# A change to a kernel

A Trainium2 kernel in raw Bass. Each change is traced through the code before it is run; then its result is given, and at the end why.

## The inputs

The reference program's inputs, by name, type and shape:

~~~text
L0_attn_x: float32 [4, 1024, 128]
L0_attn_in_proj_w: float32 [644, 128]
L0_attn_conv_w: float32 [384, 4]
L0_attn_conv_b: float32 [384]
L0_attn_dt_bias: float32 [4]
L0_attn_lambda_base: float32 [4, 32]
L0_attn_theta_base: float32 [4, 32]
L0_attn_theta_w1: float32 [128, 48]
L0_attn_theta_w2: float32 [48, 128]
L0_attn_viscosity_eta: float32 [4, 32]
L0_attn_D: float32 [4]
L0_attn_norm_w: float32 [256]
L0_attn_out_proj_w: float32 [128, 256]
L0_ffn_W_up: float32 [64, 1024]
L0_ffn_A_up: float32 [64, 64, 32]
L0_ffn_B_up: float32 [64, 64, 32]
L0_ffn_scale_up: float32 [1]
L0_ffn_bias_up: float32 [4096]
L0_ffn_W_down: float32 [64, 4096]
L0_ffn_A_down: float32 [64, 32, 64]
L0_ffn_B_down: float32 [64, 32, 64]
L0_ffn_scale_down: float32 [1]
L0_ffn_bias_down: float32 [1024]
~~~

## The kernel

This version passes the check below. Parts that the changes do not touch are left out, as marked.

~~~python
import math
from contextlib import ExitStack
import numpy as np
import concourse.bass as bass
from concourse import mybir
FP32 = mybir.dt.float32
I32 = mybir.dt.int32
U32 = mybir.dt.uint32
ALU = mybir.AluOpType
ACT = mybir.ActivationFunctionType
AX = mybir.AxisListType
P = 128
BATCH, LENGTH, DM = 4, 1024, 128
DI = 256
HEADS, HD = 4, 64
NK = 32
LORA = 48
TAPS = 4
CHUNK = 64
SEG = 512
NSEG = BATCH * LENGTH // SEG
TILES = SEG // P
NC = SEG // CHUNK
MID = CHUNK // 2 - 1
LIMIT = 30.0
EPS = 1e-5
TWO_PI_HI = 6.28125
TWO_PI_LO = 2 * math.pi - 6.28125
ROUND = 12582912.0
PI_SAFE = 3.1415925
E = 64
D1 = D2 = 32
F1 = F2 = 64
TOK = SEG * DM // (D1 * D2)
RPT = D1 * D2 // DM
GRP = 8
UNIT = GRP // 2
NG = TOK // GRP
NU = TOK // UNIT
NW = 2 * DI + 2 * 2 * NK + HEADS
C_Z, C_X, C_BC, C_DT = 0, DI, 2 * DI, 2 * DI + 4 * NK
def block_kernel(nc, x, w_in, conv_w, conv_b, dt_bias, lam_base, th_base, th_w1, th_w2, eta, d_skip,
# ... lines 43 to 45 left out
    with ctx:
        def sb(name, shape, dt=FP32):
            return ctx.enter_context(nc.sbuf_tensor(name, shape, dt))
        def sem(name):
            return ctx.enter_context(nc.semaphore(name))
        ident = sb("ident", [P, P])
        ones = sb("ones", [P, P])
        causal = sb("causal", [P, P])
# ... lines 54 to 61 left out
        win = sb("win", [P, NW])
        w1 = sb("w1", [P, LORA])
        w2 = sb("w2", [LORA, P])
        wout = sb("wout", [P, 2, DM])
        wup = sb("wup", [P, RPT, E])
        cw = sb("cw", [P, 3, TAPS])
        cb = sb("cb", [P, 3])
        dtb = sb("dtb", [P, HEADS])
        lamb = sb("lamb", [P, 1])
        thb = sb("thb", [P, 1])
        etas = sb("etas", [P, 1])
        dsk = sb("dsk", [P, 2])
        nw = sb("nw", [P, 2])
        flags = sb("flags", [P, NSEG])
        tab = sb("tab", [P, E, F1])
        wdn = sb("wdn", [P, F2 // 2, E])
        bias_u = sb("bias_u", [F1, F2])
        bias_d = sb("bias_d", [D1, D2])
        scale_u = sb("scale_u", [F1, 1])
        scale_d = sb("scale_d", [D1, 1])
        xin = sb("xin", [P, TILES, DM])
        x1 = sb("x1", [P, TILES, DM])
        xn = sb("xn", [P, TILES, DM])
        xnT = sb("xnT", [P, SEG])
        xpre = sb("xpre", [P, 3, TAPS - 1 + SEG])
# ... lines 87 to 95 left out
        phi = sb("phi", [P, NC + 1])
# ... lines 97 to 101 left out
        state = sb("state", [P, 2, HD])
# ... lines 103 to 114 left out
        xp = sb("xp", [P, 2, GRP, 2, D2])
        t1 = sb("t1", [P, 2, UNIT, 2, F1])
        hpre = sb("hpre", [F1, 2, GRP, F2])
        hh = sb("hh", [P, TOK, F2 // 2])
        hs = sb("hs", [P, 2, GRP, 2, F2])
        t2 = sb("t2", [P, 2, GRP, 2, D1])
        arena = sb("arena", [P, 33 * SEG + 12 * NC + SEG])
        at = [0]
        def carve(words):
            at[0] += words
            return arena[:, at[0] - words:at[0]]
        BLK = 3 * NC + 2 * SEG
        st = carve(4 * BLK).rearrange("p (a n) -> p a n", a=2)
        cbr = carve(4 * SEG).rearrange("p (a n) -> p a n", a=4)
        k2 = carve(2 * SEG).rearrange("p (a n) -> p a n", a=2)
# ... lines 130 to 145 left out
        kk = carve(SEG)
        at[0] = late
        xd = carve(2 * SEG).rearrange("p (a c n) -> p a c n", a=2, c=TILES)
        bt = carve(2 * SEG).rearrange("p (a c n) -> p a c n", a=2, c=TILES)
        gs = carve(4 * SEG).rearrange("p (a h c n) -> p a h c n", a=2, h=2, n=P)
        vv = carve(2 * SEG).rearrange("p (a c n) -> p a c n", a=2, n=HD)
        gg = carve(2 * SEG).rearrange("p (a n) -> p a n", a=2)
        gq = carve(2 * SEG).rearrange("p (a n) -> p a n", a=2)
        at[0] = late + 4 * SEG
        gen_st = carve(4 * SEG).rearrange("p (a n) -> p a n", a=4)
        gen_w = carve(SEG)
        gen_p = carve(SEG)
        at[0] = late + 12 * SEG
        gen_y = carve(2 * SEG).rearrange("p (a n) -> p a n", a=2)
        ss = sb("ss", [P, 2, NC, 2 * HD])
        ec = sb("ec", [P, 2 * (BLK + SEG)])
        gen_src = sb("gen_src", [P, 2, SEG])
        bank = [ctx.enter_context(nc.psum_tensor(f"bank{n}", [P, 512], FP32)) for n in range(8)]
        names = ("weights zeros consts selfs x_in var1 rstd1 xn1 xnT_ps xnT w1_ps dt_ps xbc_ps z_ps tails lora th_ps "
                 "softneg softexp soft1p softln dt_tok dtr_ps xpre_in conv xc zsilu x_tr rep_bc dtheta thsq "
                 "viol_in ok_ps okd angle sincos expd ecs stacked cbq q1 q2 k2r bt_ps g_ps btc xds u_ps gsm "
                 "states y_ps gated gsq o_ps rmsin rms x1r var2 rstd2 xn2 x2T_ps x2T lg_ps diff pexp probs "
                 "row_ps rows_in scr xi_in xr_in xp_in xrb t1_ps t1_in h_ps hpre_in h_in lgd_ps drow_ps dpexp ddiff dprobs drows_in hs_in t2_ps "
                 "t2_in y2_ps out_sb stored dv fv pl plc sum2 flag gen_src_in gen_dma gen_sel gen_x_ps gen_prod gen_y_ps gen_done gen_steps gen_loop gen_add passed").split()
        s = {n: sem("s_" + n) for n in names}
        block = ctx.enter_context(nc.Block())
        class Steps:
            def __init__(self, eng, sem_, i, per):
                self.eng, self.sem, self.i, self.per, self.n = eng, sem_, i, per, 0
            def __call__(self, ins):
                ins.then_inc(self.sem, 1)
                self.n += 1
                self.eng.wait_ge(self.sem, self.i * self.per + self.n)
            def done(self):
                assert self.n == self.per, (self.n, self.per)
        def apart(eng):
            eng.sem_inc(s["passed"], 1)
        class General:
            def __init__(self, eng, name):
                self.eng = eng
                self.runs = eng.alloc_register(f"{name}_general_runs")
                self.flag = eng.alloc_register(f"{name}_factored")
                eng.reg_mov(self.runs, 0)
            def read_flag(self, i):
                self.eng.wait_ge(s["flag"], i + 1)
                apart(self.eng)
                self.eng.reg_load(self.flag, oki[0:1, 0:1])
            def taken(self):
                return self.eng.If_eq(self.flag, 0)
            def before(self):
                return self.eng.snap(self.runs, min_val=0, max_val=NSEG)
            def count(self):
                self.eng.reg_add(self.runs, self.runs, 1)
        PAIRS = ((0, 0), (0, 1), (1, 0), (1, 1))
        def update(q, c):
            at_ = (q * TILES + c // 2) * HD
            return bank[(3, 0)[c % 2]][:, at_:at_ + HD]
        def passes(eng, one_pass):
            one_pass(0, True, False)
            with eng.Fori(1, NSEG) as i:
                one_pass(i, True, True)
            one_pass(NSEG, False, True)
        @block.sync
        def _(sp):
            for dst, src in ((win, w_in), (w1, th_w1), (w2, th_w2), (wup, w_up), (cw, conv_w), (cb, conv_b),
                             (dtb, dt_bias), (lamb, lam_base), (thb, th_base), (etas, eta), (dsk, d_skip),
                             (nw, norm_w), (wout, w_out), (flags, seg_flags), (bias_u, bias_up),
                             (bias_d, bias_down), (scale_u, scale_up), (scale_d, scale_down)):
                sp.dma_start(dst[:], src).then_inc(s["weights"], 16)
            sp.dma_start(xin[:], x[0:SEG, :].rearrange("(c p) d -> p c d", p=P)).then_inc(s["x_in"], 16)
            sp.dma_start(tab[0:D1], a_up).then_inc(s["weights"], 16)
            sp.dma_start(tab[D1:2 * D1], b_up).then_inc(s["weights"], 16)
            sp.dma_start(tab[F1:2 * F1, :, 0:D1], a_down).then_inc(s["weights"], 16)
            sp.dma_start(tab[F1:2 * F1, :, D1:2 * D1], b_down).then_inc(s["weights"], 16)
            sp.dma_start(wdn[0:F1], w_down[:, 0:F2 // 2]).then_inc(s["weights"], 16)
            sp.dma_start(wdn[F1:2 * F1], w_down[:, F2 // 2:]).then_inc(s["weights"], 16)
            general = General(sp, "sp")
            def ssm(i):
                sp.wait_ge(s["xc"], i * 3 + 3)
                for h in range(2):
                    for a, (first, second) in enumerate(((0, 0), (NK, NK), (2 * NK, 3 * NK), (3 * NK, 2 * NK))):
                        for r, src in ((0, first), (NK, second)):
                            to = h * 2 * NK + r
                            sp.dma_start(cbr[to:to + NK, a, :], cv[src:src + NK, 2, :]).then_inc(s["rep_bc"], 16)
                sp.wait_ge(s["ecs"], i + 1)
                sp.wait_ge(s["sum2"], i + 1)
                for q, h in PAIRS:
                    src, to = (2 * q + h) * NK, h * 2 * NK
                    sp.dma_start(st[to:to + NK, q], ec[src:src + NK, 0:2 * BLK]).then_inc(s["stacked"], 16)
                    sp.dma_start(st[to + NK:to + 2 * NK, q].rearrange("p (b n) -> p b n", b=2),
                                 ec[src:src + NK, :].rearrange("p (b n) -> p b n", b=2)[:, :, 0:BLK])\
                        .then_inc(s["stacked"], 16)
                general.read_flag(i)
                with general.taken():
                    n = general.before()
                    sp.wait_ge(s["gen_src_in"], n + 1)
                    for q in range(2):
                        if q == 1:
                            sp.wait_ge(s["gen_done"], n * 2 + 1)
                        for h in range(2):
                            for r in range(2):
                                src, to = (2 * q + h) * NK, h * 2 * NK + r * NK
                                for a, array in enumerate((gen_src[:, 0], cs, sn, gen_src[:, 1])):
                                    sp.dma_start(gen_st[to:to + NK, a], array[src:src + NK, :])\
                                        .then_inc(s["gen_dma"], 16)
                    general.count()
                here = i * SEG
                sp.wait_ge(s["x1r"], i * TILES + TILES)
                sp.dma_start(x1_scratch[bass.ds(here, SEG), :].rearrange("(c p) d -> p c d", p=P), x1[:])\
                    .then_inc(s["scr"], 16)
                sp.dma_start(xin[:], x[bass.ds(here + SEG, SEG), :].rearrange("(c p) d -> p c d", p=P))\
                    .then_inc(s["x_in"], 16)
                sp.wait_ge(s["xn2"], i * TILES + TILES)
                sp.dma_start(x2_scratch[bass.ds(here, SEG), :].rearrange("(c p) d -> p c d", p=P), xn[:])\
                    .then_inc(s["scr"], 16)
            def result(j):
                sp.wait_ge(s["out_sb"], j * NG + NG)
                sp.dma_start(out[bass.ds(j * SEG, SEG), :].rearrange("(n r) (q j) -> (r q) n j", r=RPT, j=D2),
                             xir[0:D1]).then_inc(s["stored"], 16)
                sp.wait_ge(s["stored"], j * 16 + 16)
            def tokens(i):
                here = i * SEG
                sp.wait_ge(s["scr"], i * 32 + 32)
                sp.dma_start(xir[D1:2 * D1], x2_scratch[bass.ds(here, SEG), :]
                             .rearrange("(n r) (q j) -> (r q) n j", r=RPT, j=D2)).then_inc(s["xi_in"], 16)
                sp.dma_start(xir[0:D1], x1_scratch[bass.ds(here, SEG), :]
                             .rearrange("(n r) (q j) -> (r q) n j", r=RPT, j=D2)).then_inc(s["xr_in"], 16)
            def one_pass(i, ssm_part, ffn_part):
                if ssm_part:
                    ssm(i)
                if ffn_part:
                    result(i - 1)
                if ssm_part:
                    tokens(i)
            passes(sp, one_pass)
            sp.wait_ge(s["stored"], 16 * NSEG)
            sp.wait_ge(s["x_in"], 16 * (NSEG + 1))
            sp.wait_ge(s["scr"], 32 * NSEG)
        @block.gpsimd
        def _(pool):
            for whole in (arena, ec, xp, t1, hs, t2, ss, causal):
                nc.gpsimd.memset(whole[:], 0.0).then_inc(s["consts"], 1)
            nc.gpsimd.memset(ones[:], 1.0).then_inc(s["consts"], 1)
            nc.gpsimd.memset(ident[:], 0.0).then_inc(s["consts"], 1)
            nc.gpsimd.memset(pick[:], 0.0).then_inc(s["consts"], 1)
            nc.gpsimd.memset(keep[:], 1.0).then_inc(s["consts"], 1)
            nc.gpsimd.memset(im_sign[:], 1.0).then_inc(s["consts"], 1)
            nc.gpsimd.memset(neg_sign[:], -1.0).then_inc(s["consts"], 1)
            nc.gpsimd.memset(re_row[:], 1.0).then_inc(s["consts"], 1)
            nc.gpsimd.memset(im_row[:], 0.0).then_inc(s["consts"], 1)
            nc.gpsimd.memset(minus_half[:], -0.5).then_inc(s["consts"], 1)
            nc.gpsimd.memset(half_pi[:], math.pi / 2).then_inc(s["consts"], 1)
            nc.gpsimd.memset(xpre[:], 0.0).then_inc(s["consts"], 1)
            nc.gpsimd.memset(phi[:], 0.0).then_inc(s["consts"], 1)
            nc.gpsimd.memset(state[:], 0.0).then_inc(s["consts"], 1)
            pool.wait_ge(s["consts"], 21)
            def shaped(ins):
                made[0] += 1
                ins.then_inc(s["selfs"], 1)
                pool.wait_ge(s["selfs"], made[0])
            made = [0]
            shaped(nc.gpsimd.affine_select(out=ident[:], in_=ident[:], compare_op=ALU.not_equal, fill=1.0, base=0,
                                           pattern=[[-1, P]], channel_multiplier=1))
            for h in range(2):
                half = slice(h * CHUNK, h * CHUNK + CHUNK)
                shaped(nc.gpsimd.memset(causal[half, half], 1.0))
                shaped(nc.gpsimd.affine_select(out=causal[half, half], in_=causal[half, half], compare_op=ALU.is_ge,
                                               fill=0.0, base=0, pattern=[[1, CHUNK]], channel_multiplier=-1))
                for column, value in ((im_sign, -1.0), (neg_sign, 1.0), (re_row, 0.0), (im_row, 1.0)):
                    shaped(nc.gpsimd.memset(column[h * CHUNK + NK:h * CHUNK + 2 * NK], value))
                shaped(nc.gpsimd.memset(pick[half, CHUNK + h * CHUNK:CHUNK + h * CHUNK + 1], 1.0))
            shaped(nc.gpsimd.memset(keep[:].rearrange("p (c n) -> p c n", n=CHUNK)[:, :, 0:1], 0.0))
            G = nc.gpsimd
            def alone(ins, sem_, value):
                ins.then_inc(sem_, 1)
                pool.wait_ge(sem_, value)
            def turned_queries(i):
                step = Steps(pool, s["plc"], i, 6)
                pool.wait_ge(s["rep_bc"], i * 256 + 256)
                apart(pool)
                step(G.tensor_scalar(tmp_p[:], cbr[:, 3], neg_sign[:, 0:1], None, ALU.mult))
                step(G.tensor_tensor(cbq[:, 0], cbr[:, 2], cbr[:, 0], ALU.mult))
                step(G.tensor_tensor(cbq[:, 1], tmp_p[:], cbr[:, 0], ALU.mult))
                step(G.tensor_tensor(tmp_p[:], tmp_p[:], cbr[:, 1], ALU.mult))
                step(G.tensor_tensor(cbq[:, 0], cbq[:, 0], tmp_p[:], ALU.add))
                step(G.tensor_tensor(tmp_p[:], cbr[:, 2], cbr[:, 1], ALU.mult))
                alone(G.tensor_tensor(cbq[:, 1], cbq[:, 1], tmp_p[:], ALU.subtract), s["cbq"], i + 1)
                step.done()
            def second_cos(i):
                pool.wait_ge(s["sincos"], i * 2 + 2)
                pool.wait_ge(s["expd"], i * 4 + 2)
                apart(pool)
                alone(G.tensor_tensor(ec[:, BLK + 2 * SEG:BLK + 3 * SEG], em, cs, ALU.mult), s["sum2"], i + 1)
            def first_deviation(i):
                pool.wait_ge(s["var1"], i + 1)
                alone(G.tensor_tensor(rstd[:], mv[:, :, 1], minus_half[:], ALU.pow), s["rstd1"], i + 1)
            def theta_squared(i):
                pool.wait_ge(s["dtheta"], i + 1)
                alone(G.tensor_tensor(rr[:, :], th[:, :], th[:, :], ALU.mult), s["thsq"], i + 1)
            def root_mean_square(i):
                pool.wait_ge(s["rmsin"], i + 1)
                alone(G.tensor_tensor(rstd[:], mv[:, :, 0], minus_half[:], ALU.pow), s["rms"], i + 1)
            def second_deviation(i):
                step = Steps(pool, s["pl"], i, 1)
                pool.wait_ge(s["var2"], i + 1)
                apart(pool)
                step(G.tensor_copy(rstd[:], mv[:, :, 1]))
                alone(G.tensor_tensor(rstd[:], rstd[:], minus_half[:], ALU.pow), s["rstd2"], i + 1)
                step.done()
            def weighted(j, groups):
                for g in groups:
                    if g == 0:
                        pool.wait_ge(s["xi_in"], j * 16 + 16)
                        pool.wait_ge(s["rows_in"], j * 2 + 2)
                        apart(pool)
                    if g >= 2:
                        pool.wait_ge(s["t1_ps"], j * NU + 2 * (g - 1))
                    n = slice(g * GRP, (g + 1) * GRP)
                    alone(G.tensor_tensor(xp[0:D1, g % 2], xir[D1:2 * D1, n].unsqueeze(2).to_broadcast([D1, GRP, 2, D2]),
                                          pb[D1:2 * D1, 0, n].unsqueeze(3).to_broadcast([D1, GRP, 2, D2]), ALU.mult),
                          s["xp_in"], j * NG + g + 1)
            def weighted_hidden(j, groups):
                for g in groups:
                    if g == 0:
                        pool.wait_ge(s["drows_in"], j * 2 + 2)
                        apart(pool)
                    if g >= 2:
                        pool.wait_ge(s["t2_ps"], j * NG + g - 1)
                    n = slice(g * GRP, (g + 1) * GRP)
                    for half in range(2):
                        f = slice(half * (F2 // 2), (half + 1) * (F2 // 2))
                        rows = slice(half * F1, (half + 1) * F1)
                        alone(G.tensor_tensor(hs[F1:2 * F1, g % 2, :, :, f],
                                              hh[rows, n].unsqueeze(2).to_broadcast([F1, GRP, 2, F2 // 2]),
                                              pb[rows, 1, n].unsqueeze(3).to_broadcast([F1, GRP, 2, F2 // 2]),
                                              ALU.mult), s["hs_in"], j * 2 * NG + 2 * g + half + 1)
            def residual(j):
                pool.wait_ge(s["xr_in"], j * 16 + 16)
                apart(pool)
                alone(G.tensor_tensor(xir[0:D1], xir[0:D1], bias_d[:, :].unsqueeze(1).to_broadcast([D1, TOK, D2]),
                                      ALU.add), s["xrb"], j + 1)
            def one_pass(i, ssm_part, ffn_part):
                j = i - 1
                if ssm_part:
                    first_deviation(i)
                if ffn_part:
                    weighted(j, (0, 1, 2, 3, 4))
                if ssm_part:
                    theta_squared(i)
                if ffn_part:
                    weighted(j, (5, 6, 7))
                if ssm_part:
                    turned_queries(i)
                    second_cos(i)
                if ffn_part:
                    residual(j)
                    weighted_hidden(j, (0, 1, 2, 3, 4, 5, 6, 7))
                if ssm_part:
                    root_mean_square(i)
                    second_deviation(i)
            passes(pool, one_pass)
        @block.scalar
        def _(act):
            act.wait_ge(s["consts"], 21)
            act.wait_ge(s["selfs"], 16)
            A = nc.scalar
            def turned_rows(i):
                act.wait_ge(s["xnT_ps"], i + 1)
                A.activation(xnT[:], bank[0][:], ACT.Copy).then_inc(s["xnT"], 1)
            def lora(i):
                act.wait_ge(s["w1_ps"], i + 1)
                A.activation(lo[0:LORA, :], bank[1][0:LORA, :], ACT.Tanh).then_inc(s["lora"], 1)
            def before_conv(i, a):
                act.wait_ge(s["tails"], i + 1)
                act.wait_ge(s["xbc_ps"], i * 3 + a + 1)
                A.activation(xpre[:, a, TAPS - 1:], bank[(3, 0, 1)[a]][:], ACT.Copy).then_inc(s["xpre_in"], 1)
            def gate(i, a):
                act.wait_ge(s["z_ps"], i * 2 + a + 1)
                A.activation(zs[:, a, :], bank[(3, 0)[a]][:], ACT.Silu).then_inc(s["zsilu"], 1)
            def soft_exp(i):
                act.wait_ge(s["softneg"], i + 1)
                A.activation(dts[:, 2, :], dts[:, 1, :], ACT.Exp).then_inc(s["softexp"], 1)
            def soft_ln(i):
                act.wait_ge(s["soft1p"], i + 1)
                A.activation(dts[:, 4, :], dts[:, 3, :], ACT.Ln).then_inc(s["softln"], 1)
            def conv_silu(i, a):
                act.wait_ge(s["conv"], i * 3 + a + 1)
                A.activation(cv[:, a, :], cv[:, a, :], ACT.Silu).then_inc(s["xc"], 1)
            def sines(i):
                act.wait_ge(s["angle"], i * 2 + 2)
                A.activation(sn[:, :], ang[:, :], ACT.Sin).then_inc(s["sincos"], 1)
                A.activation(cs[:, :], kk[:, :], ACT.Sin, bias=half_pi[:, 0:1]).then_inc(s["sincos"], 1)
            def exponentials(i):
                act.wait_ge(s["okd"], i + 1)
                A.activation(ep[:, :], dd[:, :], ACT.Exp).then_inc(s["expd"], 1)
                A.activation(em[:, :], dm[:, :], ACT.Exp).then_inc(s["expd"], 1)
                A.activation(ec[:, 0:3 * NC], fsm[:, :, :].rearrange("p a c -> p (a c)"), ACT.Exp)\
                    .then_inc(s["expd"], 1)
                A.activation(gen_src[:, 0, :], nl[:, :], ACT.Exp).then_inc(s["expd"], 1)
            def end_keys(i, q):
                act.wait_ge(s["bt_ps"], i * 2 + q + 1)
                A.activation(bt[:, q].rearrange("p c n -> p (c n)"), bank[1 + q][:], ACT.Copy).then_inc(s["btc"], 1)
            def squares(i, q):
                act.wait_ge(s["gated"], i * 2 + q + 1)
                A.activation(gq[:, q, :], gg[:, q, :], ACT.Square).then_inc(s["gsq"], 1)
            def second_norm(i):
                act.wait_ge(s["x2T_ps"], i + 1)
                A.activation(xnT[:], bank[2][:], ACT.Copy).then_inc(s["x2T"], 1)
            def up_probs(i):
                act.wait_ge(s["diff"], i + 1)
                A.activation(pr[:, 1:2], pr[:, 0:1], ACT.Exp).then_inc(s["pexp"], 1)
            def up(j, units):
                for u in units:
                    act.wait_ge(s["t1_ps"], j * NU + u + 1)
                    if u >= 2:
                        act.wait_ge(s["h_ps"], j * NU + u - 1)
                    A.activation(t1[D1:2 * D1, u % 2].rearrange("p n k f -> p (n k f)"), bank[4 + u % 2][0:D2, :],
                                 ACT.Copy).then_inc(s["t1_in"], 1)
            def gelu(j, groups):
                for g in groups:
                    act.wait_ge(s["hpre_in"], j * NG + g + 1)
                    for half in range(2):
                        f = slice(half * (F2 // 2), (half + 1) * (F2 // 2))
                        A.activation(hh[half * F1:(half + 1) * F1, g * GRP:(g + 1) * GRP], hpre[:, g % 2, :, f],
                                     ACT.Gelu).then_inc(s["h_in"], 1)
            def down_probs(j):
                act.wait_ge(s["ddiff"], j + 1)
                A.activation(pr[:, 1:2], pr[:, 0:1], ACT.Exp).then_inc(s["dpexp"], 1)
            def down(j, groups):
                for g in groups:
                    act.wait_ge(s["t2_ps"], j * NG + g + 1)
                    if g >= 2:
                        act.wait_ge(s["y2_ps"], j * NG + g - 1)
                    A.activation(t2[F1:2 * F1, g % 2].rearrange("p n k f -> p (n k f)"), bank[4 + g % 2][0:F2, :],
                                 ACT.Copy).then_inc(s["t2_in"], 1)
            def one_pass(i, ssm_part, ffn_part):
                j = i - 1
                if ssm_part:
                    turned_rows(i)
                    lora(i)
                    before_conv(i, 0)
                    before_conv(i, 1)
                    before_conv(i, 2)
                    gate(i, 0)
                    gate(i, 1)
                if ffn_part:
                    up(j, (0, 1))
                if ssm_part:
                    soft_exp(i)
                    soft_ln(i)
                if ffn_part:
                    up(j, (2, 3))
                if ssm_part:
                    conv_silu(i, 0)
                if ffn_part:
                    up(j, (4, 5))
                if ssm_part:
                    conv_silu(i, 1)
                if ffn_part:
                    up(j, (6, 7))
                if ssm_part:
                    conv_silu(i, 2)
                if ffn_part:
                    gelu(j, (0, 1))
                    up(j, (8, 9))
                    gelu(j, (2,))
                    up(j, (10, 11))
                if ssm_part:
                    sines(i)
                    exponentials(i)
                if ffn_part:
                    gelu(j, (3, 4))
                    up(j, (12, 13))
                    gelu(j, (5,))
                    up(j, (14, 15))
                    gelu(j, (6, 7))
                    down_probs(j)
                    down(j, (0, 1))
                if ssm_part:
                    end_keys(i, 0)
                    end_keys(i, 1)
                if ffn_part:
                    down(j, (2, 3, 4))
                if ssm_part:
                    squares(i, 0)
                    squares(i, 1)
                if ffn_part:
                    down(j, (5, 6))
                if ssm_part:
                    second_norm(i)
                if ffn_part:
                    down(j, (7,))
                if ssm_part:
                    up_probs(i)
            passes(act, one_pass)
        @block.vector
        def _(dve):
            dve.wait_ge(s["weights"], 16 * 24)
            dve.wait_ge(s["consts"], 21)
            dve.wait_ge(s["selfs"], 16)
            V = nc.vector
            for q in range(2):
                V.tensor_scalar(wout[:, q], wout[:, q], nw[:, q:q + 1], None, ALU.mult).then_inc(s["weights"], 1)
            def top2(step, i, layer, logits, ps):
                diff, pexp, probs, row_ps, rows_in = (s[n] for n in (
                    ("diff", "pexp", "probs", "row_ps", "rows_in"),
                    ("ddiff", "dpexp", "dprobs", "drow_ps", "drows_in"))[layer])
                step(V.tensor_copy(lg[:], logits))
                apart(dve)
                step(V.max(top[:], lg[:]))
                apart(dve)
                step(V.max_index(topi[:], top[:], lg[:]))
                step(V.tensor_scalar(pr[:, 6:8], topi[:, 0:2], float(F1), None, ALU.mult))
                V.tensor_tensor(pr[:, 0:1], top[:, 1:2], top[:, 0:1], ALU.subtract).then_inc(diff, 1)
                dve.wait_ge(pexp, i + 1)
                step(V.tensor_scalar(pr[:, 2:3], pr[:, 1:2], 1.0, None, ALU.add))
                step(V.reciprocal(pr[:, 4:5], pr[:, 2:3]))
                V.tensor_tensor(pr[:, 5:6], pr[:, 4:5], pr[:, 1:2], ALU.mult).then_inc(probs, 1)
                dve.wait_ge(row_ps, i + 1)
                V.tensor_copy(offs[:, layer].rearrange("p n k -> p k n"),
                              ps[0:1, 128:128 + 2 * TOK].rearrange("p (k n) -> p k n", k=2)).then_inc(rows_in, 1)
                V.tensor_copy(pb[:, layer].rearrange("p n k -> p k n"),
                              ps[:, 256:256 + 2 * TOK].rearrange("p (k n) -> p k n", k=2)).then_inc(rows_in, 1)
            def reduce_angle(step, ang_, k_):
                step(V.tensor_scalar(k_, ang_, 1 / (2 * math.pi), ROUND, ALU.mult, ALU.add))
                step(V.tensor_scalar(k_, k_, ROUND, None, ALU.subtract))
                step(V.scalar_tensor_tensor(ang_, k_, -TWO_PI_HI, ang_, ALU.mult, ALU.add))
                step(V.scalar_tensor_tensor(ang_, k_, -TWO_PI_LO, ang_, ALU.mult, ALU.add))
            def layernorm_stats(step, src, name, i):
                for c in range(TILES):
                    ins = V.bn_stats(stats[:, c], src[:, c])
                    if c < TILES - 1:
                        ins.then_inc(s["dv"], 1)
# ... lines 579 to 581 left out
                for c in range(TILES):
                    apart(dve)
                    step(V.bn_aggr(mv[:, c], stats[:, c]))
                V.tensor_scalar(mv[:, :, 1], mv[:, :, 1], EPS, None, ALU.add).then_inc(s[name], 1)
            general = General(dve, "dve")
            def first_norm(step, i, first):
                dve.wait_ge(s["x_in"], i * 16 + 16)
                V.tensor_scalar(xpre[:, :, 0:TAPS - 1], xpre[:, :, SEG:], flags[:, bass.ds(i, 1)], None, ALU.mult)\
                    .then_inc(s["tails"], 1)
                layernorm_stats(step, xin, "var1", i)
                dve.wait_ge(s["rstd1"], i + 1)
                if not first:
                    dve.wait_ge(s["scr"], i * 32)
                for c in range(TILES):
                    V.tensor_scalar(xn[:, c], xin[:, c], mv[:, c, 0:1], rstd[:, c:c + 1], ALU.subtract, ALU.mult)\
                        .then_inc(s["xn1"], 1)
            def softplus(step, i):
                dve.wait_ge(s["dt_ps"], i + 1)
                step(V.tensor_tensor(dts[:, 0].rearrange("p (c h) -> p c h", h=HEADS),
                                     bank[2][:, 0:TILES * HEADS].rearrange("p (c h) -> p c h", h=HEADS),
                                     dtb[:, :].unsqueeze(1).to_broadcast([P, TILES, HEADS]), ALU.add))
                V.scalar_tensor_tensor(dts[:, 1], dts[:, 0], -1.0, dts[:, 0], ALU.mult, ALU.min).then_inc(s["softneg"], 1)
            def softplus_log(step, i):
                dve.wait_ge(s["softexp"], i + 1)
                V.tensor_scalar(dts[:, 3], dts[:, 2], 1.0, None, ALU.add).then_inc(s["soft1p"], 1)
                dve.wait_ge(s["soft1p"], i + 1)
                step(V.tensor_scalar(dts[:, 5], dts[:, 3], -1.0, None, ALU.add))
# ... lines 609 to 613 left out
            def softplus_end(step, i):
                dve.wait_ge(s["softln"], i + 1)
                step(V.tensor_tensor(dts[:, 6], dts[:, 6], dts[:, 4], ALU.mult))
                step(V.tensor_tensor(dts[:, 6], dts[:, 6], dts[:, 5], ALU.add))
                step(V.tensor_scalar(dts[:, 0], dts[:, 0], 0.0, None, ALU.max))
                V.tensor_tensor(dtx[:], dts[:, 6].unsqueeze(2).to_broadcast([P, TILES * HEADS, NK]),
                                dts[:, 0].unsqueeze(2).to_broadcast([P, TILES * HEADS, NK]), ALU.add)\
                    .then_inc(s["dt_tok"], 1)
# ... lines 622 to 631 left out
            def decays(step, i):
                dve.wait_ge(s["th_ps"], i + 1)
                step(V.tensor_scalar(th[:, :], bank[1][:], thb[:, 0:1], math.pi / 2, ALU.add, ALU.min))
                V.tensor_scalar(th[:, :], th[:, :], -math.pi / 2, None, ALU.max).then_inc(s["dtheta"], 1)
                dve.wait_ge(s["dtheta"], i + 1)
                dve.wait_ge(s["dtr_ps"], i + 1)
# ... lines 638 to 647 left out
                step(V.tensor_reduce(viol[:, 0:1], dd[:, :], AX.X, ALU.max, apply_absolute_value=True))
                V.tensor_scalar(viol[:, 1:2], viol[:, 0:1], LIMIT, None, ALU.is_le).then_inc(s["viol_in"], 1)
            def phases(step, i):
                step(V.tensor_scalar(phi[:, 0:1], phi[:, NC:NC + 1], flags[:, bass.ds(i, 1)], None, ALU.mult))
# ... lines 652 to 687 left out
            def scaled_x(i, q):
                dve.wait_ge(s["x_tr"], i * 2 + q + 1)
                V.tensor_tensor(xd[:, q].rearrange("p c (h n) -> p c h n", h=2),
                                bank[(3, 0)[q]][:].rearrange("p (c h n) -> p c h n", c=TILES, h=2),
                                dtx[:].rearrange("p (c h) k -> p c h k", h=HEADS)[:, :, 2 * q:2 * q + 2, 0:1]
                                .to_broadcast([P, TILES, 2, HD]), ALU.mult).then_inc(s["xds"], 1)
# ... lines 694 to 729 left out
            def ends(step, i):
                b_re = cbr[:, 0].rearrange("p (c n) -> p c n", n=CHUNK)[:, :, CHUNK - 1]
                step(V.tensor_scalar(bend[:], b_re, im_sign[:, 0:1], None, ALU.mult))
                for q in range(2):
                    step(V.tensor_scalar(state[:, q], state[:, q], flags[:, bass.ds(i, 1)], None, ALU.mult))
            def chunked(a):
                return a.rearrange("p (c n) -> p c n", n=CHUNK)
# ... lines 737 to 755 left out
            def masked(i, q):
                for h in range(2):
                    dve.wait_ge(s["g_ps"], i * 4 + 2 * q + h + 1)
                    V.tensor_tensor(gs[:, q, h], bank[((3, 0), (1, 2))[q][h]][:].rearrange("p (c n) -> p c n", n=P),
                                    causal_ok[:, :].unsqueeze(1).to_broadcast([P, TILES, P]), ALU.mult)\
                        .then_inc(s["gsm"], 1)
# ... lines 762 to 807 left out
            def residual(i):
                dve.wait_ge(s["o_ps"], i + 1)
                V.tensor_scalar(mv[:, :, 0], bank[3][:, 0:TILES], 1.0 / DI, EPS, ALU.mult, ALU.add)\
                    .then_inc(s["rmsin"], 1)
                dve.wait_ge(s["rms"], i + 1)
                for c in range(TILES):
                    V.scalar_tensor_tensor(x1[:, c], bank[0][:, c * DM:(c + 1) * DM], rstd[:, c:c + 1], xin[:, c],
                                           ALU.mult, ALU.add).then_inc(s["x1r"], 1)
            def second_norm(step, i):
                dve.wait_ge(s["x1r"], i * TILES + TILES)
                layernorm_stats(step, x1, "var2", i)
                dve.wait_ge(s["rstd2"], i + 1)
                for c in range(TILES):
                    V.tensor_scalar(xn[:, c], x1[:, c], mv[:, c, 0:1], rstd[:, c:c + 1], ALU.subtract, ALU.mult)\
                        .then_inc(s["xn2"], 1)
            def stacked(i):
                dve.wait_ge(s["rep_bc"], i * 256 + 256)
                dve.wait_ge(s["cbq"], i + 1)
                apart(dve)
                dve.wait_ge(s["stacked"], i * 128 + 128)
                apart(dve)
            def up_router(step, i):
                dve.wait_ge(s["lg_ps"], i + 1)
                top2(step, i, 0, bank[3][0:TOK, 0:E], bank[1])
                step.done()
# ... lines 833 to 840 left out
            def down_router(j):
                step = Steps(dve, s["fv"], j, 6)
                dve.wait_ge(s["lgd_ps"], j + 1)
                top2(step, j, 1, bank[6][0:TOK, 0:E], bank[7])
                step.done()
            def results(j, groups):
                for g in groups:
                    if g == 0:
                        dve.wait_ge(s["xrb"], j + 1)
                        apart(dve)
                    dve.wait_ge(s["y2_ps"], j * NG + g + 1)
                    xr = xir[0:D1, g * GRP:(g + 1) * GRP]
                    V.scalar_tensor_tensor(xr, bank[6 + g % 2][0:D1, 0:GRP * D2].rearrange("p (n j) -> p n j", j=D2),
                                           scale_d[:, 0:1], xr, ALU.mult, ALU.add).then_inc(s["out_sb"], 1)
            def one_pass(i, ssm_part, ffn_part):
                j = i - 1
# ... lines 857 to 909 left out
                    gated(step, i, 0)
                    gated(step, i, 1)
                if ffn_part:
                    results(j, (3, 4))
                if ssm_part:
                    residual(i)
                    second_norm(step, i)
                if ffn_part:
                    results(j, (5, 6, 7))
                if ssm_part:
                    up_router(step, i)
            passes(dve, one_pass)
        @block.tensor
        def _(pe):
            T = nc.tensor
            NG = TOK // GRP
            def mm(o, l, r, start=True, stop=True):
                return T.matmul(o, l, r, start=start, stop=stop)
            pe.wait_ge(s["weights"], 16 * 24 + 2)
            pe.wait_ge(s["selfs"], 16)
            general = General(pe, "pe")
            where = [[pe.alloc_register(f"table_{set_}_{n}") for n in range(2 * GRP)] for set_ in range(2)]
            table = tab[:].rearrange("p e f -> p (e f)")
            table_b = tab[:, :, :].rearrange("p e f -> p (e f)")[:, D1:]
            def find(layer, g):
                at_ = g * 2 * GRP
                pe.reg_load(where[g % 2], offs[:, layer].rearrange("p n k -> p (n k)")[:, at_:at_ + 2 * GRP])
            def offset(n, k):
                return pe.snap(where[(n // GRP) % 2][2 * (n % GRP) + k], min_val=0, max_val=(E - 1) * F1)
            def transposes(src, dst):
                for c in range(TILES):
                    ins = T.transpose(dst[:, c * P:(c + 1) * P], src[:, c * P:(c + 1) * P], ident[:])
                return ins
            def rows(ps):
                apart(pe)
                for k in range(2):
                    mm(ps[0:1, 128 + k * TOK:128 + (k + 1) * TOK], pr[:, 6 + k:7 + k], ident[0:TOK, 0:TOK])
                for k in range(2):
                    ins = mm(ps[:, 256 + k * TOK:256 + (k + 1) * TOK],
                             pr[:, 4 + k:5 + k].to_broadcast([TOK, P]), ident[0:TOK, 0:TOK])
                return ins
            def first_norm(i):
                pe.wait_ge(s["xn1"], i * TILES + TILES)
                transposes(xn[:].rearrange("p c d -> p (c d)"), bank[0]).then_inc(s["xnT_ps"], 1)
            def projections(i):
                pe.wait_ge(s["xnT"], i + 1)
                mm(bank[1][0:LORA, :], w1[:], xnT[:]).then_inc(s["w1_ps"], 1)
                for c in range(TILES):
                    ins = mm(bank[2][:, c * HEADS:(c + 1) * HEADS], xnT[:, c * P:(c + 1) * P], win[:, C_DT:C_DT + HEADS])
                ins.then_inc(s["dt_ps"], 1)
                mm(bank[3][:], win[:, C_X:C_X + P], xnT[:]).then_inc(s["xbc_ps"], 1)
                mm(bank[0][:], win[:, C_X + P:C_X + 2 * P], xnT[:]).then_inc(s["xbc_ps"], 1)
            def more_projections(i):
                pe.wait_ge(s["lora"], i + 1)
                mm(bank[1][:], win[:, C_BC:C_BC + P], xnT[:]).then_inc(s["xbc_ps"], 1)
                for a, b in enumerate((3, 0)):
                    pe.wait_ge(s["xpre_in"], i * 3 + a + 1)
                    mm(bank[b][:], win[:, C_Z + a * P:C_Z + (a + 1) * P], xnT[:]).then_inc(s["z_ps"], 1)
            def theta(i):
                pe.wait_ge(s["xpre_in"], i * 3 + 3)
                mm(bank[1][:], w2[:], lo[0:LORA, :]).then_inc(s["th_ps"], 1)
            def dt_rows(i):
                pe.wait_ge(s["dt_tok"], i + 1)
                transposes(dtx[:].rearrange("p a k -> p (a k)"), bank[2]).then_inc(s["dtr_ps"], 1)
            def x_turned(i, q):
                pe.wait_ge(s["zsilu"], i * 2 + q + 1)
                pe.wait_ge(s["xc"], i * 3 + q + 1)
                transposes(cv[:, q], bank[(3, 0)[q]]).then_inc(s["x_tr"], 1)
            def all_within(i):
                pe.wait_ge(s["viol_in"], i + 1)
                mm(bank[1][:, 64:65], ones[:], viol[:, 1:2]).then_inc(s["ok_ps"], 1)
# ... lines 981 to 992 left out
            def end_keys(i, q):
                pe.wait_ge(s["k2r"], i * 2 + q + 1)
                transposes(k2[:, q], bank[1 + q]).then_inc(s["bt_ps"], 1)
# ... lines 996 to 1023 left out
            def outputs(i, q):
# ... lines 1025 to 1028 left out
                for c in range(TILES):
# ... lines 1030 to 1032 left out
                    for par in range(2):
                        cols = slice((2 * c + par) * CHUNK, (2 * c + par + 1) * CHUNK)
                        ins = mm(bank[1 + q][:, cols], ss[:, q, 2 * c + par], c2[:, q, cols], False, par == 1)
                ins.then_inc(s["y_ps"], 1)
            def projected(i):
# ... lines 1038 to 1042 left out
                for c in range(TILES):
                    rows_ = slice(c * P, (c + 1) * P)
                    for q in range(2):
                        ins = mm(bank[0][:, c * DM:(c + 1) * DM], gg[:, q, rows_], wout[:, q], q == 0, q == 1)
                ins.then_inc(s["o_ps"], 1)
            def second_norm(i):
                pe.wait_ge(s["xn2"], i * TILES + TILES)
                transposes(xn[:].rearrange("p c d -> p (c d)"), bank[2]).then_inc(s["x2T_ps"], 1)
            def up_router(i):
                pe.wait_ge(s["x2T"], i + 1)
                xt = xnT[:].rearrange("p (n r) -> p r n", r=RPT)
                for r in range(RPT):
                    ins = mm(bank[3][0:TOK, 0:E], xt[:, r], wup[:, r], r == 0, r == RPT - 1)
                ins.then_inc(s["lg_ps"], 1)
            def up_rows(i):
                pe.wait_ge(s["probs"], i + 1)
                rows(bank[1]).then_inc(s["row_ps"], 1)
            def up_second(j, u):
                g = u // 2
                pe.wait_ge(s["t1_in"], j * NU + u + 1)
                if u % 2 == 0 and g >= 2:
                    pe.wait_ge(s["hpre_in"], j * NG + g - 1)
                for n in range(UNIT):
                    col = ((u % 2) * UNIT + n) * F2
                    for k in range(2):
                        ins = mm(bank[6 + g % 2][0:F1, col:col + F2], t1[:, u % 2, n, k],
                                 table[:, bass.ds(offset(u * UNIT + n, k), F2)], k == 0, k == 1)
                ins.then_inc(s["h_ps"], 1)
            def up(j, units):
                for u in units:
                    if u == 0:
                        pe.wait_ge(s["rows_in"], j * 2 + 2)
                        apart(pe)
                    if u % 2 == 0:
                        find(0, u // 2)
                    pe.wait_ge(s["xp_in"], j * NG + u // 2 + 1)
                    if u >= 2:
                        pe.wait_ge(s["t1_in"], j * NU + u - 1)
                    apart(pe)
                    for n in range(UNIT):
                        for k in range(2):
                            col = (2 * n + k) * F1
                            ins = mm(bank[4 + u % 2][0:D2, col:col + F1], xp[:, (u // 2) % 2, (u % 2) * UNIT + n, k],
                                     table[:, bass.ds(offset(u * UNIT + n, k), F1)])
                    ins.then_inc(s["t1_ps"], 1)
                    if u >= 1:
                        up_second(j, u - 1)
                    if u == NU - 1:
                        up_second(j, u)
            def down_router(j):
                pe.wait_ge(s["h_in"], j * 2 * NG + 2 * NG)
                for f in range(F2 // 2):
                    ins = mm(bank[6][0:TOK, 0:E], hh[:, :, f], wdn[:, f], f == 0, f == F2 // 2 - 1)
                ins.then_inc(s["lgd_ps"], 1)
            def down_rows(j):
                pe.wait_ge(s["dprobs"], j + 1)
                rows(bank[7]).then_inc(s["drow_ps"], 1)
            def down_second(j, g):
# ... lines 1101 to 1103 left out
                for n in range(GRP):
                    for k in range(2):
                        ins = mm(bank[6 + g % 2][0:D1, n * D2:(n + 1) * D2], t2[:, g % 2, n, k],
                                 table_b[:, bass.ds(offset(g * GRP + n, k), D2)], k == 0, k == 1)
                ins.then_inc(s["y2_ps"], 1)
# ... lines 1109 to 1128 left out
            def one_pass(i, ssm_part, ffn_part):
                j = i - 1
                if ssm_part:
                    first_norm(i)
                    projections(i)
                    more_projections(i)
                if ffn_part:
                    up(j, (0, 1))
                if ssm_part:
                    theta(i)
                if ffn_part:
                    up(j, (2, 3))
                if ssm_part:
                    dt_rows(i)
                if ffn_part:
                    up(j, (4, 5, 6, 7))
                if ssm_part:
                    x_turned(i, 0)
                    x_turned(i, 1)
                if ffn_part:
                    up(j, (8, 9))
                if ssm_part:
                    all_within(i)
                if ffn_part:
                    up(j, (10, 11, 12, 13, 14, 15))
                    down_router(j)
                    down_rows(j)
                if ssm_part:
                    general_path(i)
                if ffn_part:
                    down(j, (0, 1))
                if ssm_part:
                    end_keys(i, 0)
                    end_keys(i, 1)
                    scores(i, 0)
                    scores(i, 1)
                if ffn_part:
                    down(j, (2, 3))
                if ssm_part:
                    updates(i)
                if ffn_part:
                    down(j, (4,))
                if ssm_part:
                    outputs(i, 0)
                    outputs(i, 1)
                if ffn_part:
                    down(j, (5,))
                if ssm_part:
                    projected(i)
                if ffn_part:
                    down(j, (6,))
                if ssm_part:
                    second_norm(i)
                if ffn_part:
                    down(j, (7,))
                if ssm_part:
                    up_router(i)
                    up_rows(i)
            passes(pe, one_pass)
DVE_STEPS = 119
_ORDER = ["L0_attn_x", "w_in", "conv_w", "conv_b", "dt_bias", "lam_base", "th_base", "th_w1", "th_w2", "eta", "d_skip",
# ... lines 1190 to 1199 left out
    def col(a, n=P):
        return np.repeat(a.reshape(1, -1), n, 0)
# ... lines 1202 to 1229 left out
def kernel(**inputs):
# ... lines 1231 to 1235 left out
    for name in _ORDER:
        a = np.ascontiguousarray(laid[name])
        arrays[f"in_{name}"] = a
        args.append(nc.dram_tensor(f"in_{name}", a.shape, mybir.dt.from_np(a.dtype), kind="ExternalInput").ap())
    args.append(nc.dram_tensor("out_0", (BATCH * LENGTH, DM), FP32, kind="ExternalOutput").ap())
    for name in ("x1_scratch", "x2_scratch"):
        args.append(nc.dram_tensor(name, (BATCH * LENGTH, DM), FP32, kind="Internal").ap())
# ... lines 1243 to 1246 left out
~~~

## The check

Each version is built for the chip and then run in the instruction-level simulator with its race detector on. The run must end, and the outputs must be finite and agree with the reference within bounds. A version can fail by a data race, a semaphore race, a deadlock, NaN or inf, wrong values, a read of memory that it has not written, or a refusal by the build. The simulator fills memory that was never written with NaN and refuses most reads of bytes that still belong to an earlier tile.

## Change 1, to the kernel above

~~~diff
--- before.py
+++ after.py
@@ -161,7 +161,7 @@
         ec = sb("ec", [P, 2 * (BLK + SEG)])
         gen_src = sb("gen_src", [P, 2, SEG])
         bank = [ctx.enter_context(nc.psum_tensor(f"bank{n}", [P, 512], FP32)) for n in range(8)]
-        names = ("weights zeros consts selfs x_in var1 rstd1 xn1 xnT_ps xnT w1_ps dt_ps xbc_ps z_ps tails lora th_ps "
+        names = ("weights tables scaled zeros consts selfs x_in var1 rstd1 xn1 xnT_ps xnT w1_ps dt_ps xbc_ps z_ps tails lora th_ps "
                  "softneg softexp soft1p softln dt_tok dtr_ps xpre_in conv xc zsilu x_tr rep_bc dtheta thsq "
                  "viol_in ok_ps okd angle sincos expd ecs stacked cbq q1 q2 k2r bt_ps g_ps btc xds u_ps gsm "
                  "states y_ps gated gsq o_ps rmsin rms x1r var2 rstd2 xn2 x2T_ps x2T lg_ps diff pexp probs "
@@ -207,18 +207,18 @@
             one_pass(NSEG, False, True)
         @block.sync
         def _(sp):
-            for dst, src in ((win, w_in), (w1, th_w1), (w2, th_w2), (wup, w_up), (cw, conv_w), (cb, conv_b),
-                             (dtb, dt_bias), (lamb, lam_base), (thb, th_base), (etas, eta), (dsk, d_skip),
-                             (nw, norm_w), (wout, w_out), (flags, seg_flags), (bias_u, bias_up),
-                             (bias_d, bias_down), (scale_u, scale_up), (scale_d, scale_down)):
+            sp.dma_start(xin[:], x[0:SEG, :].rearrange("(c p) d -> p c d", p=P)).then_inc(s["x_in"], 16)
+            for dst, src in ((flags, seg_flags), (win, w_in), (w1, th_w1), (dtb, dt_bias), (cw, conv_w), (cb, conv_b),
+                             (w2, th_w2), (thb, th_base), (lamb, lam_base), (etas, eta), (nw, norm_w), (wout, w_out),
+                             (dsk, d_skip), (wup, w_up), (bias_u, bias_up), (bias_d, bias_down),
+                             (scale_u, scale_up), (scale_d, scale_down)):
                 sp.dma_start(dst[:], src).then_inc(s["weights"], 16)
-            sp.dma_start(xin[:], x[0:SEG, :].rearrange("(c p) d -> p c d", p=P)).then_inc(s["x_in"], 16)
-            sp.dma_start(tab[0:D1], a_up).then_inc(s["weights"], 16)
-            sp.dma_start(tab[D1:2 * D1], b_up).then_inc(s["weights"], 16)
-            sp.dma_start(tab[F1:2 * F1, :, 0:D1], a_down).then_inc(s["weights"], 16)
-            sp.dma_start(tab[F1:2 * F1, :, D1:2 * D1], b_down).then_inc(s["weights"], 16)
-            sp.dma_start(wdn[0:F1], w_down[:, 0:F2 // 2]).then_inc(s["weights"], 16)
-            sp.dma_start(wdn[F1:2 * F1], w_down[:, F2 // 2:]).then_inc(s["weights"], 16)
+            sp.dma_start(tab[0:D1], a_up).then_inc(s["tables"], 16)
+            sp.dma_start(tab[D1:2 * D1], b_up).then_inc(s["tables"], 16)
+            sp.dma_start(tab[F1:2 * F1, :, 0:D1], a_down).then_inc(s["tables"], 16)
+            sp.dma_start(tab[F1:2 * F1, :, D1:2 * D1], b_down).then_inc(s["tables"], 16)
+            sp.dma_start(wdn[0:F1], w_down[:, 0:F2 // 2]).then_inc(s["tables"], 16)
+            sp.dma_start(wdn[F1:2 * F1], w_down[:, F2 // 2:]).then_inc(s["tables"], 16)
             general = General(sp, "sp")
             def ssm(i):
                 sp.wait_ge(s["xc"], i * 3 + 3)
@@ -283,10 +283,9 @@
             sp.wait_ge(s["scr"], 32 * NSEG)
         @block.gpsimd
         def _(pool):
-            for whole in (arena, ec, xp, t1, hs, t2, ss, causal):
-                nc.gpsimd.memset(whole[:], 0.0).then_inc(s["consts"], 1)
+            nc.gpsimd.memset(ident[:], 0.0).then_inc(s["consts"], 1)
+            nc.gpsimd.memset(causal[:], 0.0).then_inc(s["consts"], 1)
             nc.gpsimd.memset(ones[:], 1.0).then_inc(s["consts"], 1)
-            nc.gpsimd.memset(ident[:], 0.0).then_inc(s["consts"], 1)
             nc.gpsimd.memset(pick[:], 0.0).then_inc(s["consts"], 1)
             nc.gpsimd.memset(keep[:], 1.0).then_inc(s["consts"], 1)
             nc.gpsimd.memset(im_sign[:], 1.0).then_inc(s["consts"], 1)
@@ -295,10 +294,7 @@
             nc.gpsimd.memset(im_row[:], 0.0).then_inc(s["consts"], 1)
             nc.gpsimd.memset(minus_half[:], -0.5).then_inc(s["consts"], 1)
             nc.gpsimd.memset(half_pi[:], math.pi / 2).then_inc(s["consts"], 1)
-            nc.gpsimd.memset(xpre[:], 0.0).then_inc(s["consts"], 1)
-            nc.gpsimd.memset(phi[:], 0.0).then_inc(s["consts"], 1)
-            nc.gpsimd.memset(state[:], 0.0).then_inc(s["consts"], 1)
-            pool.wait_ge(s["consts"], 21)
+            pool.wait_ge(s["consts"], 11)
             def shaped(ins):
                 made[0] += 1
                 ins.then_inc(s["selfs"], 1)
@@ -315,6 +311,8 @@
                     shaped(nc.gpsimd.memset(column[h * CHUNK + NK:h * CHUNK + 2 * NK], value))
                 shaped(nc.gpsimd.memset(pick[half, CHUNK + h * CHUNK:CHUNK + h * CHUNK + 1], 1.0))
             shaped(nc.gpsimd.memset(keep[:].rearrange("p (c n) -> p c n", n=CHUNK)[:, :, 0:1], 0.0))
+            pool.wait_ge(s["zeros"], 9)
+            pool.wait_ge(s["weights"], 16 * 18)
             G = nc.gpsimd
             def alone(ins, sem_, value):
                 ins.then_inc(sem_, 1)
@@ -406,7 +404,8 @@
             passes(pool, one_pass)
         @block.scalar
         def _(act):
-            act.wait_ge(s["consts"], 21)
+            act.wait_ge(s["consts"], 11)
+            act.wait_ge(s["zeros"], 9)
             act.wait_ge(s["selfs"], 16)
             A = nc.scalar
             def turned_rows(i):
@@ -540,12 +539,16 @@
             passes(act, one_pass)
         @block.vector
         def _(dve):
-            dve.wait_ge(s["weights"], 16 * 24)
-            dve.wait_ge(s["consts"], 21)
+            V = nc.vector
+            for whole in (xpre, phi, state, ss, xp, t1, hs, t2):
+                V.memset(whole[:], 0.0).then_inc(s["zeros"], 1)
+            V.memset(ec[:, BLK + 3 * SEG:], 0.0).then_inc(s["zeros"], 1)
+            dve.wait_ge(s["zeros"], 9)
+            dve.wait_ge(s["weights"], 16 * 18)
+            dve.wait_ge(s["consts"], 11)
             dve.wait_ge(s["selfs"], 16)
-            V = nc.vector
             for q in range(2):
-                V.tensor_scalar(wout[:, q], wout[:, q], nw[:, q:q + 1], None, ALU.mult).then_inc(s["weights"], 1)
+                V.tensor_scalar(wout[:, q], wout[:, q], nw[:, q:q + 1], None, ALU.mult).then_inc(s["scaled"], 1)
             def top2(step, i, layer, logits, ps):
                 diff, pexp, probs, row_ps, rows_in = (s[n] for n in (
                     ("diff", "pexp", "probs", "row_ps", "rows_in"),
@@ -925,7 +928,8 @@
             NG = TOK // GRP
             def mm(o, l, r, start=True, stop=True):
                 return T.matmul(o, l, r, start=start, stop=stop)
-            pe.wait_ge(s["weights"], 16 * 24 + 2)
+            pe.wait_ge(s["weights"], 16 * 18)
+            pe.wait_ge(s["scaled"], 2)
             pe.wait_ge(s["selfs"], 16)
             general = General(pe, "pe")
             where = [[pe.alloc_register(f"table_{set_}_{n}") for n in range(2 * GRP)] for set_ in range(2)]
@@ -1071,6 +1075,7 @@
             def up(j, units):
                 for u in units:
                     if u == 0:
+                        pe.wait_ge(s["tables"], 16 * 6)
                         pe.wait_ge(s["rows_in"], j * 2 + 2)
                         apart(pe)
                     if u % 2 == 0:
~~~

### Trace

1. The diff, hunk by hunk.
 - Names: semaphores `tables` and `scaled` are added; `zeros` was already listed.
 - SP: the `xin` load moves first; 18 weight loads are reordered on `weights`; six loads into `tab` and `wdn` move to `tables`.
 - Pool: memsets of `arena, ec, xp, t1, hs, t2, ss, xpre, phi, state` go; `ident` and `causal` come first; the `consts` wait becomes 11; waits `zeros` 9 and `weights` 288 are added after the `selfs` block.
 - Activation engine: `consts` 11 and `zeros` 9.
 - Vector: eight whole memsets plus `ec[:, BLK + 3 * SEG:]` on `zeros`; waits `zeros` 9, `weights` 288, `consts` 11, `selfs` 16; the `wout` scaling signals `scaled`.
 - Tensor: waits `weights` 288, `scaled` 2; `up` waits `tables` 96 at u == 0.

2. Do the counts meet?
 - `weights`: flags, win, w1, dtb, cw, cb, w2, thb, lamb, etas, nw, wout, dsk, wup, bias_u, bias_d, scale_u, scale_d make 18, the same set as before. 18 × 16 = 288, and nothing else increments it now.
 - `tables`: two `a_up`/`b_up`, two `a_down`/`b_down`, two `wdn`: 6 × 16 = 96.
 - `consts`: ident, causal, ones, pick, keep, im_sign, neg_sign, re_row, im_row, minus_half, half_pi make 11.
 - `zeros`: 8 + 1 = 9. `scaled`: q = 0, 1 gives 2.
 - `selfs`: 1 for ident, 7 per h (memset, select, four columns, pick), 1 for keep: 16, unchanged.
 Apart from Pool's own step-by-step `selfs` waits in `shaped`, every threshold is the full total, so no such wait can be met by a subset of increments.

3. Several DMAs share `weights` and `tables`. Is a partial count trusted? The Trainium skill's page on DMA says an intermediate value does not tell which bytes landed, and that only the full count does. All waits name 288 or 96, the whole sum, so each implies all data landed.

4. Can the start-up hang? SP issues its 25 loads with no wait before them. Vector memsets wait on nothing. Pool's constants wait only on their own `consts` and `selfs`. Pool's new wait on `zeros` and `weights` comes after its 16 `selfs`, so Vector's `selfs` wait never depends on it. Tensor waits on `scaled`, which depends on Vector's four waits, all met. No cycle appears.

5. Who reads `tab` and `wdn` before `tables` reaches 96? Tensor reads `table[:, bass.ds(...)]` in `up`, `up_second` and `down`, `table_b` in `down_second`, and `wdn[:, f]` in `down_router`. In `one_pass`, `up(j, (0, 1))` comes before all of these. At u = 0 the wait stands ahead of the first matmul, and `up_second(j, 0)` runs only from u = 1. Pass 0 has `ffn_part` False and touches neither. In the loop the wait stays satisfied, since nothing lowers `tables`. No printed Vector, Pool or activation line reads either tensor. `hidden` and `general_path` are partly left out.

6. Are the zeroed tensors ordered against other engines' writes and reads, now that Vector does the memsets?
 - Activation writes `xpre[:, a, TAPS - 1:]` and `t1[D1:2 * D1, ...]`, `t2[F1:2 * F1, ...]`: all after `zeros` 9.
 - Pool writes `xp[0:D1, ...]`, `hs[F1:2 * F1, ...]` and `ec`: after its own `zeros` 9.
 - Tensor reads `ss`, `xp`, `t1`, `t2`. It has no `zeros` wait, but `scaled` is incremented by Vector instructions issued after Vector's wait on `zeros` 9, so the chain holds.
 - Vector itself reads `xpre` in the tails line after `zeros` 9; a same-engine read-after-write is thus covered by a semaphore.

7. Do constants still reach their readers? Tensor reads `ident` and `ones`. Its wait is `selfs` 16, and Pool waited `consts` 11 before its first `selfs`. Vector and activation wait both. Pool's `causal` blocks are rewritten under `shaped` after `consts` 11, as the off-block zeros need.

8. Pool reads weights: `residual` uses `bias_d`. Formerly the ordering came through Vector; now `weights` 288 is waited on directly. `wout` is scaled by Vector after 288 and read by Tensor after `scaled` 2.

9. `ec` is no longer wholly zeroed. Which words are read but not written? NC = 8, BLK = 3·8 + 2·512 = 1048, width 2·(1048 + 512) = 3120. The first copy reads `ec[:, 0:2096]`; the second reads 0:1048 and 1560:2608. Printed writers: activation fills 0:24; `second_cos` fills BLK+2·SEG = 2072 to 2584. The new memset covers 2584:3120, so the second copy's last 24 words, 2584:2608, are zero. The blocks at 24, 536, 1048 and 1560 (four × 512, ending at 2072) belong to Vector code in `turned`, left out. The cut at 2584 fits that layout exactly. For order of the tail, SP waits `sum2`, signalled by Pool after `zeros` 9.

10. `arena` is no longer zeroed. Is any of it read unwritten?
 - `st`: for each q, h the DMAs fill `to:to + NK` and `to + NK:to + 2 * NK`, to = 0 or 64: partitions 0-31, 32-63, 64-95, 96-127, all 2·BLK words. Complete.
 - `cbr`: to = h·64 + r, r in 0, 32, four arrays a: complete; Pool reads it after `rep_bc` 256 = 16 DMAs × 16.
 - `gen_st`: h·64 + r·32 over four arrays: complete.
 - `xd`, `gs` and `bt` get full-width writes from whole banks in `scaled_x`, `masked`, `end_keys`; `gq` from `gg`.
 - The writes of `kk`, `vv`, `k2`, `gg`, `gen_w`, `gen_p`, `gen_y`, and some of the carves, sit in lines left out; no printed line reads one before a writer.

11. Other tensors read where nothing has written them: `t1` rows outside 32-63, `hs` and `t2` rows 0-63, `xp` upper rows, `ss` off-blocks, and `state`, `phi` and `xpre` before their first writes all have a zero memset. `hh` was never zeroed and gets both halves from `gelu`.

12. Are the new instructions legal? Vector memsets are fp32 into SBUF, with at most four free dimensions (`hs` is [P, 2, 8, 2, 64]), and the `ec` slice is a plain column range. Two added semaphores leave the names list, about 135, under the 256 on the core, of which some are reserved.

13. Weighing: counts, order and coverage close on printed lines. The riskiest access is the unzeroed `arena` and `ec`, closed where visible by the full-partition DMAs into `st` and `cbr` and by `V.memset(ec[:, BLK + 3 * SEG:], 0.0)` against the read ending at 2608. What remains is an unseen arena read in a left-out function, which would show as NaN or an unwritten read. The forecast is a pass.

Verdict before the run: it passes the check (chance of passing: 83 in 100).

### Result

The version passed the check.

## Why change 1 passed

A near version read memory that it had not written, or went out of bounds:

~~~text
RuntimeError: Attempt to read data for sbuf tensor ec (id: 78) accessed memory that's partially uninitialized
~~~

From that version to this one:

~~~diff
--- before.py
+++ after.py
@@ -543,5 +543,5 @@
             for whole in (xpre, phi, state, ss, xp, t1, hs, t2):
                 V.memset(whole[:], 0.0).then_inc(s["zeros"], 1)
-            V.memset(ec[:, 2 * BLK + SEG:], 0.0).then_inc(s["zeros"], 1)
+            V.memset(ec[:, BLK + 3 * SEG:], 0.0).then_inc(s["zeros"], 1)
             dve.wait_ge(s["zeros"], 9)
             dve.wait_ge(s["weights"], 16 * 18)
~~~

The fragile place is `ec`. Pool used to zero all of it; now only `V.memset(ec[:, BLK + 3 * SEG:], 0.0)` does, and the rest must be written by its producers.

With NC = 8, BLK is 1048 and `ec` has 3120 columns. The second `st` copy splits it into halves of 1560 and takes 1048 columns of each: 0:1048 and 1560:2608. The last printed producer, `second_cos`, writes 2072:2584. So 2584:2608, 24 columns, has no printed producer, and the memset, which runs from 2584 to 3120, covers that gap.

The near version started the memset at 2 * BLK + SEG = 2608, the end of the read. Its message names `ec` as partially uninitialized. The copy into `st` is the likely reader, since the message does not name the instruction; the only differing line moves the start by those 24 columns.

Ordering also holds: SP waits on `sum2`, which Pool raises after `pool.wait_ge(s["zeros"], 9)`. In the kernel before the change, the whole-tensor memset covered the gap.

The deciding rule, that a read must find written bytes, is the checker's and comes from the message. The columns come from the code. The simulator's pass covers the left-out producers on the path it ran; whether `general.taken()` ran is not shown.

On a chip. No chip run of this version is shown, and a pass in the simulator leaves that open.

The trace in hindsight. The forecast was right, and step 9 decided it: it derived the read end 2608, the write end 2584 and the 24 columns between, which is exactly where the near version broke. Step 12 is false: "about 135" names; the changed list holds 109, still under the 256 on the core, of which some are reserved.

Steps 5, 9 and 10 left `hidden`, `general_path`, `turned` and other unprinted writers open. The result settles the `ec` blocks from 24 to 2072 and the unzeroed `arena` for the path that ran. It does not show that the general path, with `gen_st`, `gen_w`, `gen_p` and `gen_y`, was entered.

To carry over. When a whole-buffer zero fill is narrowed to the part nobody writes, compute the end of the last producer and the end of every strided or split read, and check that the fill begins at the first and reaches the second.
